# A change to a kernel

A Trainium2 kernel in raw Bass. Each change is traced through the code before it is run; then its result is given, and at the end why.

## The inputs

The reference program's inputs, by name, type and shape:

~~~text
x: float32 [6250, 128]
src: int32 [100000]
dst: int32 [100000]
edge_attr_64: float32 [100000, 64]
edge_weight: float32 [100000]
L1_gnn_ln_g: float32 [128]
L1_gnn_ln_b: float32 [128]
L1_gnn_W_l: float32 [128, 128]
L1_gnn_b_l: float32 [128]
L1_gnn_W_r: float32 [128, 128]
L1_gnn_b_r: float32 [128]
L1_gnn_att: float32 [8, 16]
L1_gnn_bias: float32 [128]
L2_gnn_W1: float32 [320, 128]
L2_gnn_b1: float32 [128]
L2_gnn_W2: float32 [128, 128]
L2_gnn_b2: float32 [128]
L2_gnn_Wn: float32 [128, 128]
L2_gnn_bn: float32 [128]
L2_gnn_gamma: float32 [128]
L2_gnn_beta: float32 [128]
L3_gnn_w_self: float32 [128, 128]
L3_gnn_b_self: float32 [128]
L3_gnn_w_neigh: float32 [128, 128]
L3_gnn_b_neigh: float32 [128]
L3_gnn_w_id: float32 [128, 128]
L3_gnn_b_id: float32 [128]
L3_gnn_a_low: float32 [128, 1]
L3_gnn_ab_low: float32 [1]
L3_gnn_a_high: float32 [128, 1]
L3_gnn_ab_high: float32 [1]
L3_gnn_a_id: float32 [128, 1]
L3_gnn_ab_id: float32 [1]
~~~

## The kernel

This version passes the check below. Parts that the changes do not touch are left out, as marked.

~~~python
from contextlib import ExitStack
import concourse.bass as bass
from concourse import mybir
F32 = mybir.dt.float32
I32 = mybir.dt.int32
U32 = mybir.dt.uint32
BF16 = mybir.dt.bfloat16
ALU = mybir.AluOpType
ACT = mybir.ActivationFunctionType
AX_X = mybir.AxisListType.X
NODES, EDGES, D, REL, HEADS = 6250, 100000, 128, 64, 8
P = 128
HC = D // HEADS
TQ = 4
NIT = 14
QB = 14
NQ = NIT * QB
NT = NQ * TQ
EPAD = NT * P
CH = 7
TP = NT // CH
NB = -(-NODES // P)
NPAD = NB * P
BT = 7
NBAT = NB // BT
QE = TQ * P
RING = 7
ROWW = D + 2 * HEADS
ZROW = EPAD + NT
PROWS = EPAD + 7 * P
# ... lines 31 to 34 left out
SLOT, WEIGHT, FIRST, HI, LO = range(5)
assert NT * P >= EDGES and NB % BT == 0 and NT % CH == 0 and QB % RING == 0 and ZROW < PROWS
def gnn_program(nc, x, src_e, dst_t, prev_t, next_t, dst_e, last_row, weight_e, rel_t,
# ... lines 38 to 41 left out
    with ExitStack() as ctx:
        def sb(name, shape, dt=F32):
            return ctx.enter_context(nc.sbuf_tensor(name, shape, dt))
        def sem(name):
            return ctx.enter_context(nc.semaphore(name))
        def dram(name, shape, dt=F32):
            return nc.dram_tensor(name, shape, dt, kind="Internal").ap()
        part_d = [dram(f"partial{l}", (PROWS, ROWW if l == 1 else D)) for l in range(4)]
# ... lines 50 to 54 left out
        ident = sb("ident", [P, P])
# ... lines 56 to 61 left out
        ones = sb("ones", [P, P])
# ... lines 63 to 65 left out
        tail_i = sb("tail_i", [TP, CH], I32)
        head_i = sb("head_i", [TP, CH], I32)
# ... lines 68 to 77 left out
        w1c = sb("w1c", [P, D])
# ... lines 79 to 86 stand in the diff
        g = sb("g", [P, RING * TQ, D])
        work = sb("work", [P, 3 * RING * QE])
        win = work[:, 0:RING * QE].rearrange("p (r f) -> p r f", f=D)
# ... lines 90 to 105 left out
        shifted = sb("shifted", [P, 2, TQ * HEADS])
# ... lines 107 to 116 stand in the diff
        agg = sb("agg", [P, BT, ROWW])
# ... lines 118 to 131 stand in the diff
        def tview(k, dt=F32):
            v = work[0:TP, k * CH * P:(k + 1) * CH * P]
# ... lines 134 to 139 left out
        def nview(buf, parts=P, dt=F32):
# ... lines 141 to 150 left out
        bank = [ctx.enter_context(nc.psum_tensor(f"bank{i}", [P, 512], F32)) for i in range(8)]
# ... lines 152 to 156 left out
        consts_made, zeros_made, zeroed = sem("consts_made"), sem("zeros_made"), sem("zeroed")
# ... lines 158 to 162 left out
        partial_done, partial_copied = sem("partial_done"), sem("partial_copied")
        partial_stored = [sem(f"partial_stored{r}") for r in range(2)]
# ... lines 165 to 167 left out
        expanded = {l: sem(f"expanded{l}") for l in (1, 2)}
        onehot_t_ready = {l: sem(f"onehot_t_ready{l}") for l in (1, 2)}
        slope_ready, leaky_ready, alpha_done, alpha_copied, alpha_t_done, scan_done, max_t_done = (
            sem(n) for n in ("slope_ready", "leaky_ready", "alpha_done", "alpha_copied", "alpha_t_done",
# ... lines 172 to 179 stand in the diff
            sem(n) for n in ("norm_ready", "xt_done", "xt_copied", "z_done", "node_out"))
# ... lines 181 to 205 stand in the diff
            return v.rearrange("(o f) -> o f", o=1)
# ... lines 207 to 213 stand in the diff
            for view, src in ((dti, dst_t), (dpi, prev_t), (dni, next_t)):
# ... lines 215 to 218 left out
            sp.dma_start(xa[:], x.rearrange("(j k) f -> k j f", k=P)).then_inc(x_in, 16)
            loads = [
                (w_lr[:, 0:D], W_l), (w_lr[:, D:], W_r), (w_ab[:, 0:D], W1[0:D, :]), (w_ab[:, D:], W1[D:2 * D, :]),
                (b_lr[:, 0:D], row(b_l)), (b_lr[:, D:], row(b_r)), (lng[:], col(ln_g)), (lnb[:], col(ln_b)),
# ... lines 223 to 231 stand in the diff
                (ab_b[:, 0:1], bcast(ab_low, P)), (ab_b[:, 1:2], bcast(ab_high, P)), (ab_b[:, 2:3], bcast(ab_id, P))]
            assert len(loads) == N_WEIGHTS
# ... lines 234 to 253 left out
                def stage(n, q):
                    i, s = n * QB + q, q % RING
                    sp.wait_ge(expanded[l], i + 1)
                    _, first = nc.values_load_multi_w_load_instructions(
                        rank0[0:1, bass.ds(i * TQ, TQ)], engines=[mybir.EngineType.SP], min_val=0, max_val=NPAD,
                        skip_runtime_bounds_check_because="a rank is below the number of nodes")
                    for t in range(TQ):
                        sp.dma_start(win[:, s * TQ + t, :], by_rank[bass.ds(first[t], P), :]).then_inc(loaded[l][s], 16)
# ... lines 262 to 268 left out
            with sp.Fori(0, NBAT) as b:
                sp.wait_ge(state_ready, b + 1)
                sp.dma_start(x3_d[bass.ds(b * (BT * P), BT * P), :].rearrange("(j k) f -> k j f", k=P),
                             x7[:]).then_inc(state_stored, 16)
# ... lines 273 to 279 stand in the diff
            for r in range(2):
                sp.wait_ge(partial_stored[r], 16 + 16 * 4 * NQ // 2)
        @block.gpsimd
        def _(pool):
# ... lines 284 to 307 left out
            def gather_quads(l, table):
                with pool.Fori(0, NIT) as n:
                    for q in range(QB):
# ... lines 311 to 313 left out
                        for t in range(TQ):
                            pool.indirect_dma_start(
                                g[:, s * TQ + t, :], None, table,
# ... lines 317 to 332 stand in the diff
                                            heads[:, c, 0:w], None).then_inc(chain_out, 16)
                pool.wait_ge(chain_out, 16 * CH * (l + 1))
# ... lines 335 to 348 left out
            for l, table in enumerate((x, xl_d, a_d, x3_d)):
# ... lines 350 to 363 left out
                        rank_rows_out(l, by_rank, b)
# ... lines 365 to 370 stand in the diff
                return nc.tensor.matmul(to, lhsT, rhs, start=start, stop=stop, skip_group_check=True)
            def flip(to, src, stop=True):
                k = src.shape[0]
                return nc.tensor.matmul(to, src, ident[0:k, 0:k], start=True, stop=stop, is_transpose=True,
                                        skip_group_check=True)
# ... lines 376 to 394 left out
            def sum_partials(l, rhs_of, rhs_ready):
                def stage(n, q):
                    i, r = n * QB + q, q % 2
                    at = NQ * l + i
                    pe.wait_ge(onehot_ready, at + 1)
                    if rhs_ready is None:
                        pe.wait_ge(gathered[q % RING], 16 * TQ * ((NQ // RING) * l + uses(n, q, RING) + 1))
                    else:
                        pe.wait_ge(rhs_ready, i + 3)
                    pe.wait_ge(partial_copied, at + (2 if l == 1 else 1))
                    for t in range(TQ):
                        last = mm(part_ps(l, r, t), onehot[:, r, t, :], rhs_of(q, t))
                    last.then_inc(partial_done, 1)
                return stage
            def gathered_rhs(q, t):
                return g[:, (q % RING) * TQ + t, :]
            def count(n, q):
                i, r = n * QB + q, q % 2
                pe.wait_ge(hist_ready, i + 1)
# ... lines 414 to 423 stand in the diff
                last.then_inc(chain_pe, 1)
            def to_columns(src, w, base):
                for r in range(BT):
                    last = flip(bank[base + r // 4][:, (r % 4) * P:(r % 4 + 1) * P], src[:, r, 0:w])
                return last
# ... lines 429 to 449 left out
            mm(bank[2][0:NB, 0:2], tri[0:NB, 0:NB], htot[:]).then_inc(hist_pe, 1)
            pe.wait_ge(hist_dve, 2)
# ... lines 452 to 459 stand in the diff
                pe.wait_ge(gathered[s], 16 * TQ * (NQ // RING + uses(n, q, RING) + 1))
# ... lines 461 to 463 left out
                for t in range(TQ):
                    to = bank[r][:, t * P:(t + 1) * P]
# ... lines 466 to 480 left out
            def maxima_t(n, q):
# ... lines 482 to 484 left out
                mm(bank[7][:, 0:TQ * HEADS], seg_max[:, r, :],
# ... lines 486 to 493 stand in the diff
            pe.wait_ge(chain_dve, 2)
            for c in range(CH):
# ... lines 496 to 502 stand in the diff
                pe.wait_ge(loaded[2][s], 16 * (TQ + 2) * (uses(n, q, RING) + 1))
                pe.wait_ge(onehot_t_ready[2], i + 1)
                pe.wait_ge(gathered[s], 16 * TQ * (2 * NQ // RING + uses(n, q, RING) + 1))
                pe.wait_ge(hidden_ready, i + 1)
                for t in range(TQ):
                    to = bank[r][:, t * P:(t + 1) * P]
# ... lines 509 to 512 left out
            def second_layer(n, q):
# ... lines 514 to 516 left out
                for t in range(TQ):
                    last = mm(bank[2 + r][:, t * D:(t + 1) * D], hid[:, r, t * P:(t + 1) * P], w2_s[:])
# ... lines 519 to 550 stand in the diff
            act.dma_start(srct[:], src_e).then_inc(src_in, 16)
# ... lines 552 to 580 left out
            def refill(used, ahead):
                def stage(n, q):
                    i, s = n * QB + q, q % RING
                    act.wait_ge(used, i + 1 + ahead)
                    nc.scalar.copy(srcq[:, s * TQ:(s + 1) * TQ],
                                   srct[:, bass.ds(i * TQ + RING * TQ, TQ)]).then_inc(src_idx_ready, 1)
                return stage
            def load_columns(l):
                def stage(n, q):
                    i, s = n * QB + q, q % RING
                    act.wait_ge(expanded[l], i + 1)
                    if l == 1:
                        act.wait_ge(scan_done, i + 1)
                    act.dma_start(lrb[:, s, :], bcast(lrank_d[bass.ds(i * TQ, TQ), :].rearrange("t e -> (t e)"), P)
                                  ).then_inc(loaded[l][s], 16)
                    if l == 1:
                        act.dma_start(pen[:, s, :, :].rearrange("p k e -> p (k e)"),
                                      pen_d[bass.ds(i * TQ * HEADS, TQ * HEADS), :]).then_inc(loaded[l][s], 16)
                    else:
                        act.dma_start(rel[0:REL, s, :], rel_t[:, bass.ds(i * QE, QE)]).then_inc(loaded[l][s], 16)
                return stage
            def root(count):
                act.wait_ge(var_ready, count + 1)
                nc.scalar.activation(std[:], var[:], ACT.Sqrt).then_inc(std_ready, 1)
            def columns_out(layer, b):
                done = NBAT * layer + b
                act.wait_ge(xt_done, done + 2)
                if layer < 3:
                    act.wait_ge(z_done, done + 1)
                nc.scalar.copy(ht7[:, 0:4, :], bank[0][:, :].rearrange("p (r n) -> p r n", n=P))
                return nc.scalar.copy(ht7[:, 4:BT, :], bank[1][:, 0:3 * P].rearrange("p (r n) -> p r n", n=P))
# ... lines 612 to 662 left out
            def hidden(n, q):
# ... lines 664 to 666 left out
                nc.scalar.activation(hid[:, r, :], bank[r][:, :], ACT.Relu, bias=b1c[:, 0:1]).then_inc(hidden_ready, 1)
# ... lines 668 to 698 stand in the diff
            dve.sem_inc(leaky_ready, 2)
            dve.sem_inc(scan_done, RING)
# ... lines 701 to 788 left out
            def hist_one_hots(n, q):
                i, r = n * QB + q, q % 2
                dve.wait_ge(hist_done, i + 1)
                for t in range(TQ):
                    v.tensor_scalar(hi1[:, r, t, :], iota_row[:, 0:NB], crec[:, r, t, HI:HI + 1], None, ALU.is_equal)
                    last = v.tensor_scalar(lo1[:, r, t, :], iota_row[:], crec[:, r, t, LO:LO + 1], None, ALU.is_equal)
                last.then_inc(hist_ready, 1)
            def transposed_one_hots(l, per_quad):
                def stage(n, q):
                    i, r, s = n * QB + q, q % 2, q % RING
                    dve.wait_ge(loaded[l][s], 16 * per_quad * (uses(n, q, RING) + 1))
                    dve.wait_ge(expanded[l], i + 1 + RING - 2)
# ... lines 801 to 816 stand in the diff
                for r in range(BT):
# ... lines 818 to 841 stand in the diff
            for c2 in range(CH):
                for c in range(c2 + 1):
# ... lines 844 to 905 left out
            dve.wait_ge(weights_in, 16 * N_WEIGHTS)
            dve.wait_ge(prep_pe, 3)
            v.tensor_tensor(b_lr[:], b_lr[:], bank[5][0:1, 0:2 * D], ALU.add)
# ... lines 909 to 920 stand in the diff
# ... lines 921 to 952 left out
            def weigh(n, q):
# ... lines 954 to 957 left out
                v.tensor_tensor(msg[:, r, :, 0:D].rearrange("p t (h c) -> p t h c", c=HC),
                                g[:, s * TQ:(s + 1) * TQ, :].rearrange("p t (h c) -> p t h c", c=HC),
                                exr.unsqueeze(3).broadcast_to([P, TQ, HEADS, HC]), ALU.mult).then_inc(weighted, 1)
            sweep(dve, [(weigh, 1), (run_maxima, 2), (leaky, 4), (one_hots(1), 2), (shift, 2),
# ... lines 962 to 967 stand in the diff
            v.tensor_tensor_scan(cmax[:, 1, :], penc[:, 0, :], cmax[:, 0, :], -BIG, ALU.add, ALU.max)
            dve.drain()
            v.tensor_tensor_scan(cmax[:, 2, ::-1], penc[:, 1, ::-1], cmax[:, 1, ::-1], -BIG, ALU.add, ALU.max)
            dve.drain()
            dve.sem_inc(chain_dve, 1)
# ... lines 973 to 1025 left out
            def messages(n, q):
# ... lines 1027 to 1029 left out
                to = msg[:, r, :, 0:D]
                v.tensor_tensor(to, bank[2 + r][:, :].rearrange("p (t f) -> p t f", f=D),
                                b2_b[:].unsqueeze(1).broadcast_to([P, TQ, D]), ALU.add)
# ... lines 1033 to 1040 stand in the diff
                    last = v.scalar_tensor_tensor(
                        out=y7[:, 4 * k:4 * k + c, :], in0=bank[2 + k][:, 0:c * D].rearrange("p (r f) -> p r f", f=D),
# ... lines 1043 to 1137 stand in the diff
    from concourse.bass_utils import run_bass_kernel_spmd
    def flat(name, count, fill):
# ... lines 1140 to 1169 left out
~~~

## The check

Each version is built for the chip and then run in the instruction-level simulator with its race detector on. The run must end, and the outputs must be finite and agree with the reference within bounds. A version can fail by a data race, a semaphore race, a deadlock, NaN or inf, wrong values, a read of memory that it has not written, or a refusal by the build. The simulator fills memory that was never written with NaN and refuses most reads of bytes that still belong to an earlier tile.

## Change 1, to the kernel above

~~~diff
--- before.py
+++ after.py
@@ -79,8 +79,8 @@
         w2_s, wn_s = sb("w2_s", [P, D]), sb("wn_s", [P, D])
         bn_s = sb("bn_s", [1, D])
         biasg_b, b2_b, gamma_b, beta_b = (sb(n, [P, D]) for n in ("biasg_b", "b2_b", "gamma_b", "beta_b"))
-        w_x, w_n = sb("w_x", [P, 3 * D]), sb("w_n", [P, 2 * D])
-        b_x, b_n = sb("b_x", [1, 3 * D]), sb("b_n", [1, D])
+        w_x, w_n = sb("w_x", [P, 2 * D]), sb("w_n", [P, 2 * D])
+        b_x, b_n = sb("b_x", [1, 2 * D]), sb("b_n", [1, 2 * D])
         a_b, ab_b = sb("a_b", [P, 3 * D]), sb("ab_b", [P, 3])
         xa = sb("xa", [P, NB, D])
         srcq = sb("srcq", [P, RING * TQ], I32)
@@ -107,10 +107,7 @@
         ex = sb("ex", [P, 2, TQ * HEADS])
         msg = sb("msg", [P, 2, TQ, ROWW])
         part_s = sb("part_s", [P, 2, TQ, ROWW])
-        cw = CH * ROWW
-        tails = work[0:TP, 0:cw].rearrange("p (c f) -> p c f", f=ROWW)
-        heads = work[0:TP, cw:2 * cw].rearrange("p (c f) -> p c f", f=ROWW)
-        cmax = work[0:HEADS, 2 * cw:2 * cw + 3 * NT].rearrange("p (k t) -> p k t", k=3)
+        cmax = work[0:HEADS, 0:3 * NT].rearrange("p (k t) -> p k t", k=3)
         cexp = sb("cexp", [TP, 4, CH, HEADS])
         nidx = sb("nidx", [P, BT], I32)
         xidx = sb("xidx", [P, BT], I32)
@@ -118,14 +115,18 @@
         y7, x7, h7 = (sb(n, [P, BT, D]) for n in ("y7", "x7", "h7"))
         ht7, nt7 = sb("ht7", [P, BT, D]), sb("nt7", [P, BT, D])
         out7 = sb("out7", [P, BT, 2 * D])
-        lhi = work[:, 0:BT * 3 * D].rearrange("p (b f) -> p b f", f=3 * D)
-        lhw = work[:, BT * 3 * D:2 * BT * 3 * D].rearrange("p (b f) -> p b f", f=3 * D)
-        lhq = work[:, 2 * BT * 3 * D:3 * BT * 3 * D].rearrange("p (b f) -> p b f", f=3 * D)
+        tails = agg[0:TP]
+        heads = out7[0:TP].rearrange("p b f -> p (b f)")[:, 0:CH * ROWW].rearrange("p (c f) -> p c f", f=ROWW)
+        own = work[:, 0:NB * D].rearrange("p (j f) -> p j f", f=D)
+        mix = work[:, NB * D:NB * D + BT * 2 * D].rearrange("p (b f) -> p b f", f=2 * D)
+        mix_a = work[:, NB * D + BT * 2 * D:NB * D + 2 * BT * 2 * D].rearrange("p (b f) -> p b f", f=2 * D)
+        mix_sq = out7
         bst = sb("bst", [P, BT, 6])
         mv = sb("mv", [P, BT, 2])
         var, std, rstd, nwt = (sb(n, [P, BT]) for n in ("var", "std", "rstd", "nwt"))
         rden = sb("rden", [P, BT, HEADS])
-        z3 = sb("z3", [P, 6, BT * 3])
+        nshift = sb("nshift", [P, BT])
+        z_id, z_mix = sb("z_id", [P, 5, BT]), sb("z_mix", [P, 5, BT * 2])
         hist = sb("hist", [NB, 8, P])
         histi = sb("histi", [NB, 2, P], I32)
         htot = sb("htot", [NB, 2])
@@ -172,8 +173,8 @@
                              "scan_done", "max_t_done"))
         shift_ready, ex_ready, weighted = (sem(n) for n in ("shift_ready", "ex_ready", "weighted"))
         hidden_ready, hidden_used, messages_ready = (sem(n) for n in ("hidden_ready", "hidden_used", "messages_ready"))
-        chain_in, chain_pe, chain_dve, chain_act, chain_out = (
-            sem(n) for n in ("chain_in", "chain_pe", "chain_dve", "chain_act", "chain_out"))
+        tails_in, heads_in, last_tails_in, last_heads_in, chain_pe, chain_dve, chain_act, chain_out = (
+            sem(n) for n in ("tails_in", "heads_in", "last_tails_in", "last_heads_in", "chain_pe", "chain_dve", "chain_act", "chain_out"))
         node_idx_ready, node_rows = sem("node_idx_ready"), sem("node_rows")
         var_ready, std_ready = sem("var_ready"), sem("std_ready")
         norm_ready, xt_done, xt_copied, z_done, node_out = (
@@ -181,25 +182,36 @@
         u_read, rel_cleared = sem("u_read"), sem("rel_cleared")
         rows_stored, rank_scattered = sem("rows_stored"), sem("rank_scattered")
         state_ready, state_stored = sem("state_ready"), sem("state_stored")
+        scale_ready, applied, split_ready = sem("scale_ready"), sem("applied"), sem("split_ready")
         mix_done, mix_copied, square_ready, mix_read, exp_wanted, exp_ready = (
             sem(n) for n in ("mix_done", "mix_copied", "square_ready", "mix_read", "exp_wanted", "exp_ready"))
         out_ready, out_stored = sem("out_ready"), sem("out_stored")
         def uses(n, q, ring):
             return (QB // ring) * n + q // ring
-        def sweep(eng, stages):
+        def sweep(eng, stages, span=1, beside=None):
             most = max(lead for _, lead in stages)
             for i in range(-most, 0):
                 for stage, lead in stages:
                     if i + lead >= 0:
                         stage(0, i + lead)
-            with eng.Fori(0, NIT - 1) as n:
-                for q in range(QB):
+            turns = NIT // span
+            with eng.Fori(0, turns - 1) as m:
+                for q in range(span * QB):
                     for stage, lead in stages:
-                        stage(n, q + lead)
-            for q in range(QB):
+                        stage(m * span, q + lead)
+                    if beside is not None:
+                        beside(m, q)
+            for q in range(span * QB):
                 for stage, lead in stages:
-                    if q + lead < QB:
-                        stage(NIT - 1, q + lead)
+                    if q + lead < span * QB:
+                        stage(NIT - span, q + lead)
+                if beside is not None:
+                    beside(turns - 1, q)
+        (STEP_STATES, STEP_FLIP, STEP_COLUMNS, STEP_PROJECT, STEP_SPLIT, STEP_DOTS, STEP_ROOT, STEP_SCORE,
+         STEP_EXP, STEP_ELU, STEP_EXP2, STEP_MIX) = range(1, 25, 2)
+        assert NIT // 2 == NBAT
+        def states(b):
+            return xa[:, bass.ds(b * BT, BT), :]
         def col(v):
             return v.rearrange("(p o) -> p o", o=1)
         def row(v):
@@ -207,7 +219,7 @@
         def bcast(v, parts):
             return v.partition_broadcast(parts)
         block = ctx.enter_context(nc.Block())
-        N_WEIGHTS = 33
+        N_WEIGHTS = 31
         @block.sync
         def _(sp):
             by_tile = "(c p) e -> p c e"
@@ -223,9 +235,9 @@
                 (attc[:], col(att.rearrange("h c -> (h c)"))), (b1c[:], col(b1)), (w1c[0:REL, :], W1[2 * D:, :]),
                 (w2_s[:], W2), (wn_s[:], Wn), (bn_s[:], row(bn)),
                 (biasg_b[:], bcast(bias, P)), (b2_b[:], bcast(b2, P)), (gamma_b[:], bcast(gamma, P)), (beta_b[:], bcast(beta, P)),
-                (w_x[:, 0:D], w_self), (w_x[:, D:2 * D], w_self), (w_x[:, 2 * D:], w_id),
+                (w_x[:, 0:D], w_self), (w_x[:, D:], w_id),
                 (w_n[:, 0:D], w_neigh), (w_n[:, D:], w_neigh),
-                (b_x[:, 0:D], row(b_self)), (b_x[:, D:2 * D], row(b_self)), (b_x[:, 2 * D:], row(b_id)), (b_n[:], row(b_neigh)),
+                (b_x[:, 0:D], row(b_self)), (b_x[:, D:], row(b_id)), (b_n[:, 0:D], row(b_neigh)),
                 (a_b[:, 0:D], bcast(a_low.rearrange("f o -> (f o)"), P)),
                 (a_b[:, D:2 * D], bcast(a_high.rearrange("f o -> (f o)"), P)),
                 (a_b[:, 2 * D:], bcast(a_id.rearrange("f o -> (f o)"), P)),
@@ -273,7 +285,7 @@
             with sp.Fori(0, NBAT) as b:
                 sp.wait_ge(out_ready, b + 1)
                 sp.dma_start(out[bass.ds(b * (BT * P), BT * P), :].rearrange("(j k) f -> k j f", k=P),
-                             y7[:]).then_inc(out_stored, 16)
+                             x7[:]).then_inc(out_stored, 16)
             sp.wait_ge(out_stored, 16 + 16 * NBAT)
             sp.wait_ge(rows_stored, 16 + 32 * NBAT)
             sp.wait_ge(state_stored, 16 + 16 * NBAT)
@@ -317,16 +329,22 @@
                                 bass.IndirectOffsetOnAxis(srcq[:, s * TQ + t:s * TQ + t + 1].bitcast(U32), 0),
                             ).then_inc(gathered[s], 16)
             def chain(l):
+                w = part_d[l].shape[1]
+                def rows_in(buf, idx, c, done):
+                    pool.indirect_dma_start(buf[:, c, 0:w], None, part_d[l],
+                                            bass.IndirectOffsetOnAxis(idx[:, c:c + 1].bitcast(U32), 0)).then_inc(done, 16)
+                for r in range(2):
+                    pool.wait_ge(partial_stored[r], 16 + 16 * ((NQ // 2) * l + (CH - 1) * TP // TQ // 2))
+                if l == 0:
+                    pool.wait_ge(zeroed, 16 * 6)
+                for c in range(CH - 1):
+                    rows_in(tails, tail_i, c, tails_in)
+                for c in range(CH - 1):
+                    rows_in(heads, head_i, c, heads_in)
                 for r in range(2):
                     pool.wait_ge(partial_stored[r], 16 + 16 * (l + 1) * NQ // 2)
-                w = part_d[l].shape[1]
-                if l == 0:
-                    pool.wait_ge(zeroed, 16 * 6)
-                for buf, idx in ((tails, tail_i), (heads, head_i)):
-                    for c in range(CH):
-                        pool.indirect_dma_start(buf[:, c, 0:w], None, part_d[l],
-                                                bass.IndirectOffsetOnAxis(idx[:, c:c + 1].bitcast(U32), 0)
-                                                ).then_inc(chain_in, 16)
+                rows_in(tails, tail_i, CH - 1, last_tails_in)
+                rows_in(heads, head_i, CH - 1, last_heads_in)
                 pool.wait_ge(chain_dve, (1, 5, 6, 7)[l])
                 for c in range(CH):
                     pool.indirect_dma_start(part_d[l], bass.IndirectOffsetOnAxis(head_i[:, c:c + 1].bitcast(U32), 0),
@@ -365,6 +383,7 @@
                 else:
                     with pool.Fori(0, NBAT) as b:
                         node_rows_in(l, b)
+        OWN_BANKS = (2, 3, 5, 7)
         @block.tensor
         def _(pe):
             def mm(to, lhsT, rhs, start=True, stop=True):
@@ -414,10 +433,17 @@
                 for t in range(TQ):
                     last = mm(bank[3][0:NB, 0:P], hi1[:, r, t, :], lo1[:, r, t, :], start=False, stop=False)
                 last.then_inc(hist_done, 1)
-            def chain_sums(l, base):
+            def tails_ready(l, c):
+                if c == 0:
+                    pe.wait_ge(tails_in, 16 * (CH - 1) * (l + 1))
+                if c == CH - 1:
+                    pe.wait_ge(last_tails_in, 16 * (l + 1))
+            def chain_sums(l):
                 w, per = (D + HEADS, 3) if l == 1 else (D, 4)
                 for c2 in range(CH):
-                    to = bank[base + c2 // per][0:TP, (c2 % per) * w:(c2 % per + 1) * w]
+                    if l != 1:
+                        tails_ready(l, c2)
+                    to = bank[c2 // per][0:TP, (c2 % per) * w:(c2 % per + 1) * w]
                     for c in range(c2 + 1):
                         last = mm(to, chain_m[:, c2 * (c2 + 1) // 2 + c, :], tails[:, c, 0:w],
                                   start=(c == 0), stop=(c == c2))
@@ -452,8 +478,7 @@
             for k in range(3):
                 last = flip(bank[2][:, P + k * NB:P + (k + 1) * NB], hist[:, 5 + k, :])
             last.then_inc(hist_pe, 1)
-            pe.wait_ge(chain_in, 16 * 2 * CH)
-            chain_sums(0, 0)
+            chain_sums(0)
             project(0, w_lr[:], b_lr[:], 2 * D, 2, lambda b: pe.wait_ge(norm_ready, b + 1), h7)
             def expand_gat(n, q):
                 i, r, s = n * QB + q, q % 2, q % RING
@@ -486,8 +511,8 @@
                    ident[0:TQ * HEADS, 0:TQ * HEADS]).then_inc(max_t_done, 1)
             sweep(pe, [(scores, 3), (expand_gat, 5), (scores_t, 3), (maxima_t, 2),
                        (sum_partials(1, lambda q, t: msg[:, q % 2, t, :], weighted), 1)])
-            pe.wait_ge(chain_in, 16 * 4 * CH)
             for c in range(CH):
+                tails_ready(1, c)
                 last = flip(bank[3 + c // 4][0:HEADS, (c % 4) * TP:(c % 4 + 1) * TP],
                             tails[:, c, D + HEADS:ROWW])
             last.then_inc(chain_pe, 1)
@@ -496,7 +521,7 @@
                 last = flip(bank[5][0:TP, c * HEADS:(c + 1) * HEADS], cmax[:, 2, c * TP:(c + 1) * TP])
             last.then_inc(chain_pe, 1)
             pe.wait_ge(chain_dve, 4)
-            chain_sums(1, 0)
+            chain_sums(1)
             project(1, w_ab[:], None, 2 * D, 2, lambda b: pe.wait_ge(norm_ready, NBAT + b + 1), h7)
             def expand_mlp(n, q):
                 i, r, s = n * QB + q, q % 2, q % RING
@@ -519,32 +544,44 @@
                 last.then_inc(hidden_used, 1)
             sweep(pe, [(second_layer, 1), (expand_mlp, 2),
                        (sum_partials(2, lambda q, t: msg[:, q % 2, t, 0:D], messages_ready), 1)])
-            pe.wait_ge(chain_in, 16 * 6 * CH)
-            chain_sums(2, 0)
+            chain_sums(2)
             project(2, wn_s[:], bn_s[:], D, 4, lambda b: pe.wait_ge(node_rows, 16 * BT * (2 * NBAT + b + 1)), agg)
-            sweep(pe, [(sum_partials(3, gathered_rhs, None), 0)])
-            pe.wait_ge(chain_in, 16 * 8 * CH)
-            chain_sums(3, 0)
+            def own_projections(b, q):
+                if q == STEP_FLIP:
+                    pe.wait_ge(norm_ready, 2 * NBAT + b + 1)
+                    pe.wait_ge(xt_copied, 3 * NBAT + b + 1)
+                    to_columns(x7, D, 0).then_inc(xt_done, 1)
+                if q == STEP_PROJECT:
+                    pe.wait_ge(xt_copied, 3 * NBAT + b + 2)
+                    for r in range(BT):
+                        to = bank[OWN_BANKS[r // 2]][:, (r % 2) * 2 * D:(r % 2 + 1) * 2 * D]
+                        mm(to, ht7[:, r, :], w_x[:], stop=False)
+                        last = mm(to, ones[0:1, :], b_x[:], start=False)
+                    last.then_inc(z_done, 1)
+            sweep(pe, [(sum_partials(3, gathered_rhs, None), 0)], 2, own_projections)
+            chain_sums(3)
             with pe.Fori(0, NBAT) as b:
-                pe.wait_ge(norm_ready, 2 * NBAT + b + 1)
-                pe.wait_ge(xt_copied, 3 * NBAT + b + 1)
-                to_columns(x7, D, 0)
-                to_columns(h7, D, 2).then_inc(xt_done, 1)
-                pe.wait_ge(xt_copied, 3 * NBAT + b + 2)
+                pe.wait_ge(norm_ready, 3 * NBAT + b + 1)
+                pe.wait_ge(xt_copied, 4 * NBAT + b + 1)
+                to_columns(h7, D, 0).then_inc(xt_done, 1)
+                pe.wait_ge(xt_copied, 4 * NBAT + b + 2)
+                pe.wait_ge(mix_copied, b + 1)
                 for r in range(BT):
-                    pe.wait_ge(mix_copied, BT * b + r + 1)
-                    to = bank[4 + r % 4]
-                    mm(to[:, 0:3 * D], ht7[:, r, :], w_x[:], stop=False)
-                    mm(to[:, 0:2 * D], nt7[:, r, :], w_n[:], start=False, stop=False)
-                    mm(to[:, 0:3 * D], ones[0:1, :], b_x[:], start=False).then_inc(mix_done, 1)
+                    to = bank[4 + r // 2][:, (r % 2) * 2 * D:(r % 2 + 1) * 2 * D]
+                    mm(to, ht7[:, r, :], w_n[:], stop=False)
+                    for k in range(2):
+                        mm(to[:, k * D:(k + 1) * D], ident[:], own[:, bass.ds(b * BT + r, 1), :].rearrange("p o f -> p (o f)"),
+                           start=False, stop=False)
+                    last = mm(to, ones[0:1, :], b_n[:], start=False)
+                last.then_inc(mix_done, 1)
         @block.scalar
         def _(act):
             act.sem_inc(partial_copied, 2)
             act.sem_inc(alpha_copied, 2)
             act.sem_inc(ex_ready, 2)
             act.sem_inc(hidden_ready, 2)
-            act.sem_inc(mix_copied, 4)
-            for s in (xt_copied, node_out):
+            act.sem_inc(mix_copied, 1)
+            for s in (xt_copied, node_out, applied):
                 act.sem_inc(s, 1)
             for s in partial_stored + [rows_stored, state_stored, out_stored]:
                 act.sem_inc(s, 16)
@@ -668,31 +705,82 @@
             act.wait_ge(rel_cleared, 1)
             sweep(act, [(put_partials(2), 0), (load_columns(2), RING + 1), (hidden, 2),
                         (refill(expanded[2], RING), 2)])
+            def apply_norm(of, count, stored):
+                act.wait_ge(scale_ready, count + 1)
+                act.wait_ge(stored[0], stored[1])
+                for r in range(BT):
+                    last = nc.scalar.activation(x7[:, r, :], of[:, r, :], ACT.Identity, bias=nshift[:, r:r + 1],
+                                                scale=rstd[:, r:r + 1])
+                return last
+            def new_states(b):
+                root(3 * NBAT + 2 * b + 1)
+                apply_norm(h7, b, (state_stored, 16 + 16 * b)).then_inc(applied, 1)
+                act.drain()
+                nc.scalar.copy(states(b), x7[:]).then_inc(state_ready, 1)
             columns_out(2, 0).then_inc(xt_copied, 1)
             with act.Fori(0, NBAT - 1) as b:
                 root(3 * NBAT + 2 * b)
                 columns_out(2, b + 1).then_inc(xt_copied, 1)
-                root(3 * NBAT + 2 * b + 1)
-            for k in range(2):
-                root(3 * NBAT + 2 * (NBAT - 1) + k)
-            sweep(act, [(refill(partial_done, 3 * NQ + 2), 0), (put_partials(3), 0)])
-            with act.Fori(0, NBAT) as b:
-                columns_out(3, b)
-                nc.scalar.copy(nt7[:, 0:4, :], bank[2][:, :].rearrange("p (r n) -> p r n", n=P))
-                nc.scalar.copy(nt7[:, 4:BT, :], bank[3][:, 0:3 * P].rearrange("p (r n) -> p r n", n=P)).then_inc(xt_copied, 1)
-                act.wait_ge(mix_read, b + 1)
-                for r in range(BT):
-                    act.wait_ge(mix_done, BT * b + r + 1)
-                    nc.scalar.activation(lhi[:, r, :], bank[4 + r % 4][:, 0:3 * D], ACT.Relu).then_inc(mix_copied, 1)
+                new_states(b)
+            root(3 * NBAT + 2 * (NBAT - 1))
+            new_states(NBAT - 1)
+            def gate(z, k, count):
+                act.wait_ge(exp_wanted, count + 1)
+                if k == 0:
+                    nc.scalar.activation(z[:, 2, :], z[:, 1, :], ACT.Sqrt).then_inc(exp_ready, 1)
+                else:
+                    nc.scalar.activation(z[:, 2, :], z[:, 1, :], ACT.Exp, scale=(1.0, -1.0)[k - 1]).then_inc(exp_ready, 1)
+            def own_columns(b, q):
+                if q == STEP_COLUMNS:
+                    columns_out(3, b).then_inc(xt_copied, 1)
+                if q == STEP_SPLIT:
+                    act.wait_ge(z_done, 3 * NBAT + b + 2)
+                    act.wait_ge(mix_read, b + 1)
+                    for k in range(4):
+                        c = 2 if k < 3 else 1
+                        z = bank[OWN_BANKS[k]][:, 0:c * 2 * D].rearrange("p (r f) -> p r f", f=2 * D)
+                        nc.scalar.copy(own[:, bass.ds(b * BT + 2 * k, c), :], z[:, :, 0:D])
+                        nc.scalar.activation(y7[:, 2 * k:2 * k + c, :], z[:, :, D:], ACT.Relu)
+                    act.drain()
+                    nc.scalar.activation(h7[:], y7[:], ACT.Square).then_inc(split_ready, 1)
+                for k, at in enumerate((STEP_ROOT, STEP_EXP, STEP_EXP2)):
+                    if q == at:
+                        gate(z_id, k, 3 * b + k)
+            sweep(act, [(refill(partial_done, 3 * NQ + 2), 0), (put_partials(3), 0)], 2, own_columns)
+            def mix_rows(b):
+                act.wait_ge(mix_done, b + 1)
+                act.wait_ge(mix_read, NBAT + b + 1)
+                for k in range(4):
+                    c = 2 if k < 3 else 1
+                    last = nc.scalar.activation(mix[:, 2 * k:2 * k + c, :],
+                                                bank[4 + k][:, 0:c * 2 * D].rearrange("p (r f) -> p r f", f=2 * D), ACT.Relu)
+                last.then_inc(mix_copied, 1)
+            def squares(b):
                 act.drain()
-                nc.scalar.activation(lhq, lhi, ACT.Square).then_inc(square_ready, 1)
-                act.wait_ge(exp_wanted, 3 * b + 1)
-                nc.scalar.activation(z3[:, 2, :], z3[:, 1, :], ACT.Sqrt).then_inc(exp_ready, 1)
-                act.wait_ge(exp_wanted, 3 * b + 2)
-                nc.scalar.activation(z3[:, 2, :], z3[:, 1, :], ACT.Exp).then_inc(exp_ready, 1)
-                act.wait_ge(exp_wanted, 3 * b + 3)
-                nc.scalar.activation(z3[:, 2, :], z3[:, 1, :], ACT.Exp, scale=-1.0).then_inc(exp_ready, 1)
-                root(5 * NBAT + b)
+                nc.scalar.activation(mix_sq[:], mix, ACT.Square).then_inc(square_ready, 1)
+            def gates(b):
+                for k in range(3):
+                    gate(z_mix, k, 3 * NBAT + 3 * b + k)
+            def results(b):
+                apply_norm(y7, NBAT + b, (out_stored, 16 + 16 * b)).then_inc(out_ready, 1)
+            def mix_step(b):
+                mix_rows(b)
+                root(5 * NBAT + b - 1)
+                squares(b)
+                results(b - 1)
+            columns_out(4, 0).then_inc(xt_copied, 1)
+            mix_rows(0)
+            squares(0)
+            columns_out(4, 1).then_inc(xt_copied, 1)
+            gates(0)
+            with act.Fori(1, NBAT - 1) as b:
+                mix_step(b)
+                columns_out(4, b + 1).then_inc(xt_copied, 1)
+                gates(b)
+            mix_step(NBAT - 1)
+            gates(NBAT - 1)
+            root(5 * NBAT + NBAT - 1)
+            results(NBAT - 1)
         @block.vector
         def _(dve):
             v = nc.vector
@@ -801,16 +889,20 @@
                     v.tensor_scalar(onehot_t[:, r, :], lrb[:, s, :], iota_col[:, 0:1], None,
                                     ALU.is_equal).then_inc(onehot_t_ready[l], 1)
                 return stage
-            def add_chain(l, base):
+            def heads_ready(l):
+                dve.wait_ge(heads_in, 16 * (CH - 1) * (l + 1))
+                dve.wait_ge(last_heads_in, 16 * (l + 1))
+            def add_chain(l):
                 per = 4
                 dve.wait_ge(chain_pe, l + 1 + (2 if l > 1 else 0))
+                heads_ready(l)
                 for k in range(2):
                     c0, c1 = k * per, min(CH, (k + 1) * per)
                     v.tensor_tensor(heads[:, c0:c1, 0:D], heads[:, c0:c1, 0:D],
-                                    bank[base + k][0:TP, 0:(c1 - c0) * D].rearrange("p (c f) -> p c f", f=D), ALU.add)
+                                    bank[k][0:TP, 0:(c1 - c0) * D].rearrange("p (c f) -> p c f", f=D), ALU.add)
                 dve.drain()
                 dve.sem_inc(chain_dve, 1)
-            def layer_norm(to, of, count):
+            def norm_stats(of):
                 for r in range(BT):
                     v.bn_stats(bst[:, r, :], of[:, r, :])
                 dve.drain()
@@ -818,24 +910,29 @@
                     v.bn_aggr(mv[:, r, :], bst[:, r, :])
                 dve.drain()
                 v.tensor_scalar(var[:], mv[:, :, 1], EPS, None, ALU.add).then_inc(var_ready, 1)
+            def norm_scale(count):
                 dve.wait_ge(std_ready, count + 1)
                 v.reciprocal(rstd[:], std[:])
                 dve.drain()
-                v.tensor_tensor(nwt[:], rstd[:], rstd[:], ALU.mult)
+                v.scalar_tensor_tensor(out=nwt[:], in0=rstd[:], scalar=-0.5, in1=rstd[:], op0=ALU.mult, op1=ALU.mult)
                 dve.drain()
                 v.tensor_tensor(nwt[:], nwt[:], var[:], ALU.mult)
                 dve.drain()
-                v.tensor_scalar(nwt[:], nwt[:], -0.5, 1.5, ALU.mult, ALU.add)
-                dve.drain()
-                v.tensor_tensor(rstd[:], rstd[:], nwt[:], ALU.mult)
-                dve.drain()
+                v.scalar_tensor_tensor(out=rstd[:], in0=nwt[:], scalar=1.5, in1=rstd[:], op0=ALU.add, op1=ALU.mult)
+                dve.drain()
+            def norm_shift(count):
+                norm_scale(count)
+                v.scalar_tensor_tensor(out=nshift[:], in0=mv[:, :, 0], scalar=-1.0, in1=rstd[:], op0=ALU.mult, op1=ALU.mult)
+                dve.drain()
+                dve.sem_inc(scale_ready, 1)
+            def layer_norm(to, of, count):
+                norm_stats(of)
+                norm_scale(count)
                 for r in range(BT):
                     v.tensor_scalar(to[:, r, :], of[:, r, :], mv[:, r, 0:1], rstd[:, r:r + 1], ALU.subtract, ALU.mult)
                 dve.drain()
             def next_indices(b):
                 v.tensor_copy(nidx[:], node_row[:, bass.ds(b * BT + BT, BT)]).then_inc(node_idx_ready, 1)
-            def states(b):
-                return xa[:, bass.ds(b * BT, BT), :]
             def bc7(v2):
                 return v2.unsqueeze(1).broadcast_to([P, BT, D])
             sweep(dve, [(one_hots(0), 0), (hist_one_hots, 0)])
@@ -909,12 +1006,11 @@
             v.tensor_scalar(w_lr[:], w_lr[:], lng[:, 0:1], None, ALU.mult)
             v.tensor_scalar(att_m[:], hmask[:], attc[:, 0:1], None, ALU.mult)
             v.tensor_scalar(w_n[:, D:], w_n[:, D:], -1.0, None, ALU.mult)
-            v.tensor_tensor(b_x[:, 0:D], b_x[:, 0:D], b_n[:], ALU.add)
-            v.tensor_tensor(b_x[:, D:2 * D], b_x[:, D:2 * D], b_n[:], ALU.subtract)
+            v.tensor_scalar(b_n[:, D:], b_n[:, 0:D], -1.0, None, ALU.mult)
             v.memset(w1c[REL:P, :], 0.0)
             dve.drain()
             dve.wait_ge(x_in, 16)
-            add_chain(0, 0)
+            add_chain(0)
             with dve.Fori(0, NBAT) as b:
                 dve.wait_ge(node_rows, 16 * BT * (b + 1))
                 v.tensor_tensor(y7[:], agg[:, :, 0:D], states(b), ALU.add)
@@ -962,6 +1058,7 @@
                         (transposed_one_hots(1, TQ + 2), 6)])
             tail_m, head_m = tails[:, :, D + HEADS:], heads[:, :, D + HEADS:]
             dve.wait_ge(chain_pe, 2)
+            heads_ready(1)
             v.tensor_copy(cmax[:, 0, 0:4 * TP], bank[3][0:HEADS, 0:4 * TP])
             v.tensor_copy(cmax[:, 0, 4 * TP:NT], bank[4][0:HEADS, 0:3 * TP])
             dve.drain()
@@ -1033,8 +1130,9 @@
                 dve.drain()
                 v.tensor_scalar(to, to, 0.0, None, ALU.max).then_inc(messages_ready, 1)
             sweep(dve, [(messages, 1), (transposed_one_hots(2, TQ + 2), 3), (one_hots(2), 2)])
-            add_chain(2, 0)
+            add_chain(2)
             def updated(b):
+                v.tensor_tensor(nt7[:], states(b), bc7(beta_b[:]), ALU.add)
                 dve.wait_ge(z_done, 2 * NBAT + b + 2)
                 for k in range(2):
                     c = (4, 3)[k]
@@ -1043,95 +1141,140 @@
                         scalar=0.0, in1=xa[:, bass.ds(b * BT + 4 * k, c), :], op0=ALU.max, op1=ALU.add)
                 last.then_inc(u_read, 1)
                 dve.drain()
-                layer_norm(h7, y7, 3 * NBAT + 2 * b)
+                norm_stats(y7)
+                norm_scale(3 * NBAT + 2 * b)
+                for r in range(BT):
+                    v.scalar_tensor_tensor(out=y7[:, r, :], in0=y7[:, r, :], scalar=mv[:, r, 0:1], in1=gamma_b[:],
+                                           op0=ALU.subtract, op1=ALU.mult)
+                dve.drain()
+                dve.wait_ge(applied, b + 1)
+                for r in range(BT):
+                    v.scalar_tensor_tensor(out=h7[:, r, :], in0=y7[:, r, :], scalar=rstd[:, r:r + 1], in1=nt7[:, r, :],
+                                           op0=ALU.mult, op1=ALU.add)
+                dve.drain()
             def summed(b):
                 dve.wait_ge(xt_done, 2 * NBAT + b + 2)
                 next_indices(b)
-            def residual(b):
-                v.tensor_tensor(y7[:], h7[:], bc7(gamma_b[:]), ALU.mult)
-                dve.drain()
-                v.tensor_tensor(y7[:], y7[:], bc7(beta_b[:]), ALU.add)
-                dve.drain()
-                v.tensor_tensor(y7[:], y7[:], states(b), ALU.add)
-                dve.drain()
-                dve.wait_ge(state_stored, 16 + 16 * b)
-                layer_norm(x7, y7, 3 * NBAT + 2 * b + 1)
-                dve.sem_inc(state_ready, 1)
-                v.tensor_copy(states(b), x7[:])
+            def normalised(b):
+                norm_stats(h7)
+                norm_shift(3 * NBAT + 2 * b + 1)
             summed(0)
             with dve.Fori(0, NBAT - 1) as b:
                 updated(b)
                 summed(b + 1)
-                residual(b)
+                normalised(b)
             updated(NBAT - 1)
-            residual(NBAT - 1)
-            sweep(dve, [(one_hots(3), 0)])
-            add_chain(3, 0)
+            normalised(NBAT - 1)
+            def squared_norm(z):
+                v.tensor_scalar(z[:, 1, :], z[:, 1, :], 1e-34, None, ALU.max)
+                dve.drain()
+                dve.sem_inc(exp_wanted, 1)
+            def score(z, k, count):
+                ab = ab_b[:, 2:3] if k == 1 else ab_b[:, 0:2]
+                dve.wait_ge(exp_ready, count + 1)
+                v.reciprocal(z[:, 3, :], z[:, 2, :])
+                dve.drain()
+                v.tensor_tensor(z[:, 3, :], z[:, 3, :], z[:, 1, :], ALU.mult)
+                dve.drain()
+                v.tensor_tensor(z[:, 3, :], z[:, 3, :], z[:, 2, :], ALU.add)
+                dve.drain()
+                v.tensor_scalar(z[:, 3, :], z[:, 3, :], 0.5, 1e-16, ALU.mult, ALU.add)
+                dve.drain()
+                v.reciprocal(z[:, 3, :], z[:, 3, :])
+                dve.drain()
+                v.tensor_tensor(z[:, 0, :], z[:, 0, :], z[:, 3, :], ALU.mult)
+                dve.drain()
+                v.tensor_tensor(z[:, 0, :].rearrange("p (b k) -> p b k", k=k), z[:, 0, :].rearrange("p (b k) -> p b k", k=k),
+                                ab.unsqueeze(1).broadcast_to([P, BT, k]), ALU.add)
+                dve.drain()
+                v.tensor_scalar(z[:, 1, :], z[:, 0, :], 0.0, None, ALU.min)
+                v.tensor_scalar(z[:, 4, :], z[:, 0, :], 0.0, -5.0, ALU.max, ALU.add)
+                dve.drain()
+                dve.sem_inc(exp_wanted, 1)
+            def elu(z, count):
+                dve.wait_ge(exp_ready, count + 2)
+                v.scalar_tensor_tensor(out=z[:, 1, :], in0=z[:, 2, :], scalar=5.0, in1=z[:, 4, :],
+                                       op0=ALU.mult, op1=ALU.add)
+                dve.drain()
+                dve.sem_inc(exp_wanted, 1)
+            def sigmoid(z, count):
+                dve.wait_ge(exp_ready, count + 3)
+                v.tensor_scalar(z[:, 3, :], z[:, 2, :], 1.0, None, ALU.add)
+                dve.drain()
+                v.reciprocal(z[:, 3, :], z[:, 3, :])
+                dve.drain()
+                v.tensor_scalar(z[:, 3, :], z[:, 3, :], 3.0, None, ALU.mult)
+                dve.drain()
+            def own_gate(b, q):
+                if q == STEP_STATES:
+                    dve.wait_ge(xt_done, 3 * NBAT + b + 1)
+                    v.tensor_copy(x7[:], states(b)).then_inc(norm_ready, 1)
+                if q == STEP_DOTS:
+                    dve.wait_ge(split_ready, b + 1)
+                    v.tensor_tensor(nt7[:], y7[:], bc7(a_b[:, 2 * D:]), ALU.mult)
+                    v.tensor_reduce(z_id[:, 1, :], h7[:], AX_X, ALU.add)
+                    dve.drain()
+                    v.tensor_reduce(z_id[:, 0, :], nt7[:], AX_X, ALU.add)
+                    squared_norm(z_id)
+                if q == STEP_SCORE:
+                    score(z_id, 1, 3 * b)
+                if q == STEP_ELU:
+                    elu(z_id, 3 * b)
+                if q == STEP_MIX:
+                    sigmoid(z_id, 3 * b)
+                    v.tensor_tensor(y7[:], y7[:], z_id[:, 3, :].unsqueeze(2).broadcast_to([P, BT, D]), ALU.mult)
+                    dve.drain()
+                    v.tensor_tensor(states(b), states(b), y7[:], ALU.add)
+                    dve.drain()
+                    dve.sem_inc(mix_read, 1)
             dve.wait_ge(state_stored, 16 + 16 * NBAT)
-            with dve.Fori(0, NBAT) as b:
+            sweep(dve, [(one_hots(3), 0)], 2, own_gate)
+            add_chain(3)
+            def neighbours(b):
                 dve.wait_ge(node_rows, 16 * BT * (3 * NBAT + b + 1))
-                dve.wait_ge(xt_done, 3 * NBAT + b + 1)
+                dve.wait_ge(xt_done, 4 * NBAT + b + 1)
                 v.tensor_tensor(h7[:], agg[:, :, 0:D],
                                 rdeg[:, bass.ds(b * BT, BT)].unsqueeze(2).broadcast_to([P, BT, D]), ALU.mult)
-                v.tensor_copy(x7[:], states(b))
                 dve.drain()
                 dve.sem_inc(norm_ready, 1)
                 next_indices(b)
-                dve.wait_ge(mix_copied, BT * (b + 1) + 4)
-                parts = "p b (k f) -> p (b k) f"
-                v.tensor_tensor(lhw, lhi, a_b[:].unsqueeze(1).broadcast_to([P, BT, 3 * D]), ALU.mult)
-                dve.drain()
-                v.tensor_reduce(z3[:, 0, :], lhw.rearrange(parts, k=3), AX_X, ALU.add)
+            parts = "p b (k f) -> p (b k) f"
+            def dots(b):
+                dve.wait_ge(mix_copied, b + 2)
+                v.tensor_tensor(mix_a, mix, a_b[:, 0:2 * D].unsqueeze(1).broadcast_to([P, BT, 2 * D]), ALU.mult)
+                dve.drain()
+                v.tensor_reduce(z_mix[:, 0, :], mix_a.rearrange(parts, k=2), AX_X, ALU.add)
+            def gates(b):
+                count = 3 * NBAT + 3 * b
                 dve.wait_ge(square_ready, b + 1)
-                v.tensor_reduce(z3[:, 1, :], lhq.rearrange(parts, k=3), AX_X, ALU.add)
-                dve.drain()
-                v.tensor_scalar(z3[:, 1, :], z3[:, 1, :], 1e-34, None, ALU.max)
-                dve.drain()
-                dve.sem_inc(exp_wanted, 1)
-                dve.wait_ge(exp_ready, 3 * b + 1)
-                v.reciprocal(z3[:, 3, :], z3[:, 2, :])
-                dve.drain()
-                v.tensor_tensor(z3[:, 3, :], z3[:, 3, :], z3[:, 1, :], ALU.mult)
-                dve.drain()
-                v.tensor_tensor(z3[:, 3, :], z3[:, 3, :], z3[:, 2, :], ALU.add)
-                dve.drain()
-                v.tensor_scalar(z3[:, 3, :], z3[:, 3, :], 0.5, 1e-16, ALU.mult, ALU.add)
-                dve.drain()
-                v.reciprocal(z3[:, 3, :], z3[:, 3, :])
-                dve.drain()
-                v.tensor_tensor(z3[:, 0, :], z3[:, 0, :], z3[:, 3, :], ALU.mult)
-                dve.drain()
-                v.tensor_tensor(z3[:, 0, :].rearrange("p (b k) -> p b k", k=3),
-                                z3[:, 0, :].rearrange("p (b k) -> p b k", k=3),
-                                ab_b[:].unsqueeze(1).broadcast_to([P, BT, 3]), ALU.add)
-                dve.drain()
-                v.tensor_scalar(z3[:, 1, :], z3[:, 0, :], 0.0, None, ALU.min)
-                v.tensor_scalar(z3[:, 4, :], z3[:, 0, :], 0.0, -5.0, ALU.max, ALU.add)
-                dve.drain()
-                dve.sem_inc(exp_wanted, 1)
-                dve.wait_ge(exp_ready, 3 * b + 2)
-                v.scalar_tensor_tensor(out=z3[:, 1, :], in0=z3[:, 2, :], scalar=5.0, in1=z3[:, 4, :],
-                                       op0=ALU.mult, op1=ALU.add)
-                dve.drain()
-                dve.sem_inc(exp_wanted, 1)
-                dve.wait_ge(exp_ready, 3 * b + 3)
-                v.tensor_scalar(z3[:, 3, :], z3[:, 2, :], 1.0, None, ALU.add)
-                dve.drain()
-                v.reciprocal(z3[:, 3, :], z3[:, 3, :])
-                dve.drain()
-                v.tensor_tensor(lhw.rearrange(parts, k=3), lhi.rearrange(parts, k=3),
-                                z3[:, 3, :].unsqueeze(2).broadcast_to([P, BT * 3, D]), ALU.mult)
+                v.tensor_reduce(z_mix[:, 1, :], mix_sq[:].rearrange(parts, k=2), AX_X, ALU.add)
+                dve.drain()
+                squared_norm(z_mix)
+                score(z_mix, 2, count)
+                elu(z_mix, count)
+                sigmoid(z_mix, count)
+                v.tensor_tensor(mix_a.rearrange(parts, k=2), mix.rearrange(parts, k=2),
+                                z_mix[:, 3, :].unsqueeze(2).broadcast_to([P, BT * 2, D]), ALU.mult)
                 dve.drain()
                 dve.sem_inc(mix_read, 1)
-                dve.wait_ge(out_stored, 16 + 16 * b)
-                v.tensor_tensor(h7[:], lhw[:, :, 0:D], lhw[:, :, D:2 * D], ALU.add)
-                dve.drain()
-                v.tensor_tensor(h7[:], h7[:], lhw[:, :, 2 * D:], ALU.add)
-                dve.drain()
-                v.scalar_tensor_tensor(out=h7[:], in0=h7[:], scalar=3.0, in1=states(b), op0=ALU.mult, op1=ALU.add)
-                dve.drain()
-                layer_norm(y7, h7, 5 * NBAT + b)
-                dve.sem_inc(out_ready, 1)
+                v.tensor_tensor(y7[:], mix_a[:, :, 0:D], mix_a[:, :, D:], ALU.add)
+                dve.drain()
+                v.tensor_tensor(y7[:], y7[:], states(b), ALU.add)
+                dve.drain()
+                norm_stats(y7)
+            neighbours(0)
+            neighbours(1)
+            dots(0)
+            gates(0)
+            with dve.Fori(1, NBAT - 1) as b:
+                neighbours(b + 1)
+                dots(b)
+                norm_shift(5 * NBAT + b - 1)
+                gates(b)
+            dots(NBAT - 1)
+            norm_shift(5 * NBAT + NBAT - 2)
+            gates(NBAT - 1)
+            norm_shift(5 * NBAT + NBAT - 1)
 def kernel(**inputs):
     import numpy as np
     import concourse.bacc as bacc
~~~

### Trace

1. Hunks in order.
 - Buffers: `w_x`, `b_x`, `b_n` resized. `tails` becomes `agg[0:TP]`, `heads` a view of `out7`, `cmax` the start of `work`. New `own`, `mix`, `mix_a` in `work`; `mix_sq = out7`; new `nshift`, `z_id`, `z_mix`.
 - Semaphores: `chain_in` splits into `tails_in`, `heads_in`, `last_tails_in`, `last_heads_in`. New `scale_ready`, `applied`, `split_ready`.
 - `sweep` gains `span` and `beside`; STEP constants 1, 3 … 23. `N_WEIGHTS` is 31. The output store reads `x7`.
 - Pool `chain`: six of seven columns are fetched early.
 - PE: `tails_ready`, `chain_sums` without base, `own_projections` (banks 0, 1 and 2, 3, 5, 7), a final loop on banks 0, 1 and 4..7.
 - ACT: `apply_norm`, `new_states`, `own_columns`, a pipelined tail. DVE: split norm, `own_gate`, pipelined tail.

2. Sizes. NB=49, so `own` takes 6272 floats; `mix` and `mix_a` take 1792 each, ending at 9856 of `work`'s 3*7*512=10752. `heads` needs 7*144=1008 of `out7`'s 1792. `cmax` needs 2352. The load list loses one `w_self` and one `b_self` row: 33-2=31. The unloaded half of `b_n` is written by `v.tensor_scalar(b_n[:, D:], b_n[:, 0:D], -1.0` after `weights_in`. All fit.

3. Does `agg` as `tails` meet an old reader? At layer l the early fetch waits for `partial_stored` of that layer. Those partials follow the earlier node phase: PE finishes `project(2)` on `agg` before its layer 3 sweep, and layers 1 and 2 gather tables built from the DVE reads. `out7` as `heads` follows the stored tables in the same way. Closed.

4. Do the early columns hold finished rows? TP=112 and six columns are 672 tiles, 168 quads, 84 per parity. The wait is `16 + 16 * ((NQ // 2) * l + 84)`, with 16 preloaded. The index contents are not printed, but a column c of `tail_i` covers tiles of chunk c. The DMA counts are 96 per layer on `tails_in` and `heads_in`, 16 on the last ones; the waits match at full totals.

5. Own sweep. Turns = 14/2 = 7 = NBAT, with q up to 27 and 28 even and a multiple of 7, so r and s remain right. The steps ascend: DVE 1, PE 3, ACT 5, PE 7, ACT 9, DVE 11, ACT 13, DVE 15, ACT 17, DVE 19, ACT 21, DVE 23. Each waits for a smaller q on another engine, so no cycle. For b=0: `norm_ready` 2*7+1 from the state copy, `xt_copied` 22 (one preload plus 21), `z_done` 3*7+2. `mix_read` 1 is its old preload. `states(b)` in `x7` follows `state_stored`, which follows ACT's copy. Closed.

6. Final pipeline, N=7. `neighbours(0)` needs `xt_done` 4N+1, which stands after the own flips; `neighbours(1)` needs 4N+2, after the PE flip of b=0. `columns_out(4, 0)` gives `xt_copied` 4N+2, PE multiplies, `mix_rows(0)` needs `mix_read` N+1, met. `dots(0)` needs `mix_copied` 2. At b=1 `mix_rows(1)` needs N+2 from `gates(0)`; `norm_shift(5N)` needs `root(5N)`. Last trip: `norm_shift(5N+6)` matches `root(5 * NBAT + NBAT - 1)`. No deadlock.

7. Are `rstd`, `nshift` and `y7` overwritten under ACT's `results`? The next `norm_scale` waits on `std_ready` from a root issued after `results`, and the Trainium skill's PSUM page calls ScalarE's queue strict FIFO. `y7` in `gates(b)` comes after `exp_ready` increments that follow `results(b-1)`. In layer 2, `h7` is protected by `applied`. Closed.

8. Now the removed waits. `pe.wait_ge(chain_in, 16 * 2 * CH * ...)` had implied all partials stored, therefore all `part_ps` banks copied by ACT. The new `tails_ready(l, 0)` no longer implies that for all 196 quads: the `partial_stored` wait before its fetches covers only quads 0..167. Can PE reach the chain's banks while ACT still copies quads 194 and 195?

9. Layers 0, 2 and 3 write banks 0 and 1. In layer 2 these hold `expand_mlp` output, read by `hidden` before `second_layer`, which precedes the last partial. In layer 3 they hold column flips, whose copying PE awaited at STEP_PROJECT. Partials of layer 3 must lie in the banks left over by `OWN_BANKS = (2, 3, 5, 7)` and the columns, that is 4 and 6. These layers close.

10. Layer 1 writes other banks before its last wait: `flip(bank[3 + c // 4][0:HEADS, ...` with c=0..3 in bank 3 and c=4, 5 in bank 4; only c=6 calls for `last_tails_in`. By the end of the sweep the six early columns may have landed, so PE may pass c=0..5 at once after its last `sum_partials(1)`.

11. Which banks does `part_ps(1, ...)` use? The definition is left out. ROWW=144, four tiles make 576 floats, more than a 512 bank, so two banks are needed. The wait `at + 2` with a preload of 2 means all earlier quads copied, so layer 1 is single buffered over two banks. Banks 0 and 1 hold `expand_gat`, bank 7 `maxima_t`, and scores and their transposes take others. Banks 4 and 6 serve the other layers, so bank 4 is a likely half for layer 1 too; bank 3 would be no better.

12. If bank 4 it is, trip c=4 flips with `start=True` on partitions 0..7 of bank 4 while ACT's copy of quad 195 reads partitions 0..127 there. Between them stands no wait: `partial_copied` is last awaited before quad 195's own matmuls. The PSUM page says two engines on one bank and quadrant collide, and the flip would also replace a partial not yet copied.

13. Other places: `heads_ready(1)` on DVE precedes the `head_m` use; `tail_m` is covered through `chain_pe` 2. `own` in `work` is written in layer 3, after `win` and `cmax` have served. The early gathers read `part_d[l]` while stores to later rows of it proceed; the rows differ, unless accesses are taken as the whole tensor.

14. Forecast: counts, sizes and the pipelines hold. The weak point is the lost ordering between the layer 1 flips in banks 3 and 4 and ACT's last partial copy, an unordered PSUM access if the hidden `part_ps` names one of those banks; the early DRAM gathers add a smaller risk of the same class. A data race is the likelier result.

Verdict before the run: it fails with a data race (chance of passing: 42 in 100).

### Result

The version failed with a data race.

~~~text
PsumBankConflict: PSUM bank conflict (core 0): Activation READ(bank4) and the earlier PE WRITE(bank4) both use PSUM bank 4, partitions 0-31, and nothing orders them: the earlier instruction is PE instruction #5299 and engine Activation is only synchronized with PE instructions through #5293.
Prior Instruction I-5172 :  PE Matmult out=[dt.float32@bank4_set+112:[[512, 8], [1, 112]]] in=[dt.float32@ident_set:[[128, 112], [1, 112]], dt.float32@agg_set+856:[[1008, 112], [1, 8]]] start_tensor_calc=True stop_tensor_calc=True is_transpose=True tile_size=(128, 32) tile_position=(0, 0) 
Current Instruction I-8514 : ACT TensorCopy wait:S[partial_stored1]>=3136 out=[dt.float32@part_s_set+576:[[1152, 128], [1, 288]]] in=[dt.float32@bank4_set:[[512, 128], [1, 288]]] 
~~~

## Trying a fix

Steps 8 to 12 found it: the PE `is_transpose` write to `bank4_set+112` is column c=5, and the ACT read of 288 floats is half of the last `part_ps(1, ...)`, since `partial_stored1>=3136` is 16 + 16 * (98 + 97), the 98 parity-1 stores of layer 0 and the 97 of layer 1 before quad 195. PE must await `partial_copied` at `NQ * (l + 1) + 2`.

~~~diff
--- before.py
+++ after.py
@@ -436,4 +436,5 @@
             def tails_ready(l, c):
                 if c == 0:
+                    pe.wait_ge(partial_copied, NQ * (l + 1) + 2)
                     pe.wait_ge(tails_in, 16 * (CH - 1) * (l + 1))
                 if c == CH - 1:
~~~

With 2 preloaded and one increment per quad, the new count is reached only by the layer's last copy, so every chain write follows it, in layers 0, 2 and 3 too. ACT's copies need nothing from the chain, so no deadlock arises, and the next layer's increments follow PE's wait. The early gathers keep their place. The left-out code of layers 2 and 3 and the new final pipeline, which the fault hid, carry the remaining risk. Chance of passing: 72 in 100.

The patched version passed the check.

The patched version passes, so the added wait orders the layer 1 flips behind ACT's last copy; it was not run on a chip. The early gathers stay. The wait also stands in layers 0, 2 and 3, which no run showed to need it, and there it holds even the first chain sums until the last copy is done. Whether it could stand at the layer 1 flips alone depends on `part_ps`, which is left out, and no run tried it. One increment of `partial_copied` per quad is inferred, as `put_partials` is left out.

## Why change 1 failed

The rule is the one in the message and in the Trainium skill's PSUM page: two engines on one bank and quadrant need an order. Before the change, `pe.wait_ge(chain_in, 16 * 4 * CH)` gave it, since Pool fetched no chain row until all partials were copied and stored.

The PSUM page gives a collision as a hardware error with wrong data. Even without simultaneous access, a flip landing first would overwrite an uncopied partial, so results on a chip could be wrong; that is not run.

The trace in hindsight. The trace's forecast of a data race was right. Steps 8, 10 and 12 decided it. Step 11 reached bank 4 by guess, as `part_ps` is left out; the message settles it. Step 4's column contents, step 9's `must lie in the banks left over` and step 11's single buffering also rest on left-out lines. Step 9 closes layer 0 without giving a reason for it; the patched version waits there too, so its pass does not test that. Steps 13 and 14 named the early gathers as a smaller risk; the patched version keeps them and passes the check.

To carry over. When a wait on a whole phase is split so that part of the work starts early, list what the old wait also ordered, and check each PSUM bank written early against the other engine's last copy out of it.
